# A change to a kernel

A Trainium2 kernel in Tile for eight cores. Each change is traced through the code before it is run; then its result is given, and at the end why.

## The inputs

From the reference program:

~~~python
kernel_name = 'mk_prb_d1_jaxref_r8_29ecdc'
_drawn_inputs = setup_float32
def setup_float32(seed: int=0):
    np.random.seed(seed)
    _w = jnp.asarray
    def _L0_attn_setup():
        import jax, jax.numpy as jnp
        import numpy as np
        B, T, C, H = (2, 256, 128, 16)
        D = C // H
        def _alibi_slopes(n_heads):
            return 2.0 ** (-(8.0 / n_heads) * jnp.arange(1, n_heads + 1, dtype=jnp.float32))
        key = jax.random.key(0)
        k1, k2, k3 = jax.random.split(key, 3)
        return {'x': jax.random.normal(k1, (B, T, C), dtype=jnp.float32), 'w_attn': jax.random.normal(k2, (C, 3 * C), dtype=jnp.float32) * 0.02, 'b_attn': jnp.zeros((3 * C,), dtype=jnp.float32), 'w_proj': jax.random.normal(k3, (C, C), dtype=jnp.float32) * 0.02, 'b_proj': jnp.zeros((C,), dtype=jnp.float32)}
    _L0_attn_in = _L0_attn_setup()
    def _L0_ffn_setup():
        import jax, jax.numpy as jnp
        import numpy as np
        E, H, I = (8, 128, 512)
        B, S = (4, 256)
        key = jax.random.key(0)
        k0, k1, k2, k3 = jax.random.split(key, 4)
        s = 0.02
        return {'hidden_states': jax.random.normal(k0, (B, S, H), dtype=jnp.float32), 'w1': jax.random.normal(k1, (E, H, I), dtype=jnp.float32) * s, 'b1': jnp.zeros((E, I), dtype=jnp.float32), 'w2': jax.random.normal(k2, (E, I, H), dtype=jnp.float32) * s, 'b2': jnp.zeros((E, H), dtype=jnp.float32), 'wr': jax.random.normal(k3, (H, E), dtype=jnp.float32) * s, 'br': jnp.zeros((E,), dtype=jnp.float32)}
    _L0_ffn_in = _L0_ffn_setup()
    _d = {'L0_attn_x': _L0_attn_in['x'], 'L0_attn_w_attn': _L0_attn_in['w_attn'], 'L0_attn_b_attn': _L0_attn_in['b_attn'], 'L0_attn_w_proj': _L0_attn_in['w_proj'], 'L0_attn_b_proj': _L0_attn_in['b_proj'], 'L0_ffn_w1': _L0_ffn_in['w1'], 'L0_ffn_b1': _L0_ffn_in['b1'], 'L0_ffn_w2': _L0_ffn_in['w2'], 'L0_ffn_b2': _L0_ffn_in['b2'], 'L0_ffn_wr': _L0_ffn_in['wr'], 'L0_ffn_br': _L0_ffn_in['br']}
    _x0 = _d['L0_attn_x']
    _d['L0_attn_x'] = jax.random.normal(jax.random.fold_in(jax.random.key(0), 1), (8, 512, 128), dtype=_x0.dtype)
    del _x0
    return _d
def setup_float32(seed=0):
    import zlib
    import numpy as np
    out = dict(_drawn_inputs(seed))
    spreads = {'L0_attn_b_attn': (0.0, 0.382),
     'L0_attn_b_proj': (0.0, 0.1),
     'L0_ffn_b1': (0.0, 0.631),
     'L0_ffn_b2': (0.0, 0.1),
     'L0_ffn_br': (0.0, 0.1)}
    factors = {'L0_attn_w_attn': 3.866}
    for name, (base, spread) in spreads.items():
        noise = np.random.default_rng([zlib.crc32(name.encode()), seed]).standard_normal(out[name].shape)
        drawn = base * np.exp(spread * noise) if base else spread * noise
        out[name] = jnp.asarray(drawn.astype(out[name].dtype))
    for name, factor in factors.items():
        out[name] = (out[name] * factor).astype(out[name].dtype)
    return out
def setup_inputs():
    return {k: jnp.asarray(v).astype(jnp.bfloat16) for k, v in setup_float32(0).items()}
~~~

## The kernel

This version passes the check below.

~~~python
import ml_dtypes
import numpy as np
import concourse.bass as bass
from concourse import mybir
from concourse.replica_groups import (
    PhysicalAddress,
    get_dma_mask_from_physical,
    logical_to_physical_core_id,
)
BF = mybir.dt.bfloat16
F16 = mybir.dt.float16
F32 = mybir.dt.float32
I32 = mybir.dt.int32
U32 = mybir.dt.uint32
AF = mybir.ActivationFunctionType
OP = mybir.AluOpType
AX = mybir.AxisListType
ET = mybir.EngineType
T, C, H, D = 512, 128, 16, 8
E, I = 8, 512
W = 64
ND = 7
NW = E + ND
S = NW * W
SC = float(1.0 / np.sqrt(8.0))
NF = 34
BIG = 1024.0
def input_shard_spec():
    return {"L0_attn_x": (("core_a", "core_b", "hbm"), None, None)}
def _bf(a):
    return np.asarray(a, dtype=np.float32).astype(ml_dtypes.bfloat16)
def _consts():
    p = np.arange(128)
    cb = np.zeros((128, 400), np.float32)
    cb[:, 0:128] = np.eye(128)
    cb[:, 128:256] = p[:, None] < p[None, :]
    cb[:, 256:384] = 1.0
    for h in range(H):
        lim = 71.0 - 32.0 * 2.0 ** (-(8.0 / H) * (h + 1))
        cb[8 * h : 8 * h + 8, 384 + h] = 1000 * SC / lim
    cf = np.zeros((128, 144), np.float32)
    cf[:, 80:144] = (np.arange(8)[None, :] <= np.arange(8)[:, None]).reshape(1, 64)
    cf[:, 0:8] = p[:, None] + 128 * np.arange(8)[None, :]
    cf[:, 8:16] = np.arange(8)[None, :]
    cf[:, 16:24] = 64 * np.arange(8)[None, :]
    cf[:, 24:80] = np.tile(64.0 * (1 + np.arange(7)), 8)[None, :]
    pos = np.arange(T)
    r = np.arange(1, 16)
    feat = np.zeros((NF, T + 2), np.float32)
    feat[0, 0:T] = 1.0
    feat[1, 0:T] = pos - pos % 2
    feat[2, 0:T] = pos % 2
    feat[3:18, 0:T] = pos[None, :] // 32 == r[:, None]
    feat[18:33, 0:T] = -BIG * (pos[None, :] // 32 < r[:, None])
    feat[33, 0:T] = 1.0
    feat[0, T] = 1.0
    feat[33, T + 1] = 1.0
    aug = np.zeros((NF - 1, 2, 4, 4, 32), np.float32)
    for h in range(H):
        g, j = divmod(h, 4)
        s = 2.0 ** (-(8.0 / H) * (h + 1)) * np.sqrt(8.0)
        s1 = float(_bf(s))
        s2 = float(_bf(s - s1))
        s3 = float(_bf(s - s1 - s2))
        for i, v in enumerate((s1, s2, s3)):
            aug[0, 0, g, j, 8 + i] = v
            aug[0, 0, g, j, 11 + i] = v
            aug[1, 1, g, j, 8 + i] = 1.0
            aug[2, 1, g, j, 11 + i] = 1.0
        aug[1, 0, g, j, 14] = -1.0
        aug[0, 1, g, j, 14] = s1
        for i in range(15):
            aug[3 + i, 1, g, j, 15 + i] = 1.0
            aug[18 + i, 0, g, j, 15 + i] = 1.0
    es = np.zeros((8, 512), np.float32)
    for e in range(8):
        es[e, 64 * e : 64 * e + 64] = 1.0
    ft = np.einsum("rap,rt->pat", aug[1:, :, 0].reshape(NF - 2, 2, 128), feat[1 : NF - 1, 0:T])
    return _bf(cb), cf, _bf(feat), _bf(aug.reshape(NF - 1, 1024)), _bf(es), _bf(ft)
def kernel(tc, ins, outs):
    nc = tc.nc
    x = ins["L0_attn_x"]
    out = outs[0]
    cb_n, cf_n, feat_n, aug_n, es_n, ft_n = _consts()
    cb_d = nc.inline_tensor(cb_n, name="c_bf")
    cf_d = nc.inline_tensor(cf_n, name="c_f32")
    feat_d = nc.inline_tensor(feat_n, name="c_feat")
    aug_d = nc.inline_tensor(aug_n, name="c_aug")
    es_d = nc.inline_tensor(es_n, name="c_es")
    ft_d = nc.inline_tensor(ft_n.reshape(128, 1024), name="c_ft")
    mult, add, sub = OP.mult, OP.add, OP.subtract
    tri_of = lambda c: c[:, 80:144].rearrange("p (e i) -> p e i", i=8)
    with (
        tc.sbuf_pool(name="sb", bufs=1) as sb,
        tc.sbuf_pool(name="pp", bufs=8) as pp,
        tc.psum_pool(name="ps", bufs=1) as ps,
        tc.manual_schedule(engines={ET.PE, ET.Activation, ET.DVE}),
    ):
        def t(shape, dt, name):
            return sb.tile(shape, dt, name=name)
        def misc(shape, dt, name):
            return ps.tile(shape, dt, name=name, tag="misc", bufs=2)
        nc.scalar.preload_act_table_set("natural_log_exp_and_others")
        xs = t([128, 4, 128], BF, "xs")
        nc.sync.dma_start(out=xs[:], in_=x[0].rearrange("(p k) c -> p k c", k=4))
        cb = t([128, 400], BF, "cb")
        nc.scalar.dma_start(out=cb[:], in_=cb_d[:, :])
        wa = t([128, 384], BF, "wa")
        nc.sync.dma_start(out=wa[:], in_=ins["L0_attn_w_attn"][:, :])
        wr = t([128, 8], BF, "wr")
        nc.sync.dma_start(out=wr[:], in_=ins["L0_ffn_wr"][:, :])
        ident, ustr, ones = cb[:, 0:128], cb[:, 128:256], cb[:, 256:384]
        lim = cb[:, 384:400]
        wu = t([128, 512], BF, "wu")
        nc.vector.memset(wu[:].bitcast(U32), 0)
        eps = t([128, 1], F32, "eps")
        nc.vector.memset(eps[:], 1e-5)
        augl = t([128, 2, 4, 4, 32], BF, "augl")
        nc.vector.memset(augl[:].rearrange("r a g j d -> r (a g j d)").bitcast(U32), 0)
        feat = t([128, T + 2], BF, "feat")
        nc.vector.memset(feat[:].bitcast(U32), 0)
        nc.scalar.dma_start(out=feat[0:NF], in_=feat_d[:, :])
        nc.scalar.dma_start(
            out=augl[0 : NF - 1].rearrange("r a g j d -> r (a g j d)"), in_=aug_d[:, :]
        )
        ba = ins["L0_attn_b_attn"]
        nc.sync.dma_start(
            out=augl[NF - 1 : NF, :, :, :, 0:8].rearrange("r a g j d -> r (a g j) d"),
            in_=ba[0:256].rearrange("(r n d) -> r n d", r=1, d=8),
        )
        wqk = t([128, 2, 4, 4, 32], BF, "wqk")
        nc.gpsimd.memset(wqk[:].rearrange("p a g j d -> p (a g j d)").bitcast(U32), 0)
        nc.gpsimd.tensor_copy(
            out=wqk[:, :, :, :, 0:8].rearrange("p a g j d -> p (a g j) d"),
            in_=wa[:, 0:256].rearrange("p (n d) -> p n d", d=8),
        )
        bcol = t([128, 3], BF, "bcol")
        nc.sync.dma_start(out=bcol[:], in_=ba[:].rearrange("(a p) -> p a", p=128))
        v = t([128, 4, 16, 32], BF, "v")
        nc.gpsimd.memset(v[:].rearrange("p k h d -> p (k h d)").bitcast(U32), 0)
        nc.gpsimd.memset(v[:].rearrange("p k h d -> p (k h) d")[:, :, 8:9], 1.0)
        cf = t([128, 144], F32, "cf")
        nc.sync.dma_start(out=cf[:], in_=cf_d[:, :])
        iop, io8, e64 = cf[:, 0:8], cf[:, 8:16], cf[:, 16:24]
        thr = cf[:, 24:80].rearrange("p (e i) -> p e i", i=7)
        ft = t([128, 2, T], BF, "ft")
        nc.sync.dma_start(out=ft[:].rearrange("p a t -> p (a t)"), in_=ft_d[:, :])
        brb = t([128, 8], BF, "brb")
        nc.gpsimd.dma_start(out=brb[:], in_=ins["L0_ffn_br"][:].partition_broadcast(128))
        wp = t([128, 128], BF, "wp")
        nc.sync.dma_start(out=wp[:], in_=ins["L0_attn_w_proj"][:, :])
        w1s = t([128, 8, 512], BF, "w1s")
        w2s = t([128, 8, 4, 128], BF, "w2s")
        nc.sync.dma_start(out=w1s[:], in_=ins["L0_ffn_w1"].rearrange("e h i -> h e i"))
        nc.sync.dma_start(
            out=w2s[:], in_=ins["L0_ffn_w2"].rearrange("e (p k) c -> p e k c", k=4)
        )
        e8 = t([128, S], BF, "e8")
        nc.gpsimd.memset(e8[:, 0:512].bitcast(U32), 0)
        nc.gpsimd.dma_start(out=e8[0:8, 0:512], in_=es_d[:, :])
        b1s = t([128, 512], BF, "b1s")
        nc.gpsimd.memset(b1s[:].bitcast(U32), 0)
        nc.gpsimd.dma_start(out=b1s[0:8, :], in_=ins["L0_ffn_b1"][:, :])
        b2s = t([128, 128], BF, "b2s")
        nc.gpsimd.memset(b2s[:].bitcast(U32), 0)
        nc.gpsimd.dma_start(out=b2s[0:8, :], in_=ins["L0_ffn_b2"][:, :])
        bpb = t([128, 128], BF, "bpb")
        nc.gpsimd.dma_start(out=bpb[:], in_=ins["L0_attn_b_proj"][:].partition_broadcast(128))
        iot = t([128, S], F16, "iot")
        nc.gpsimd.iota(
            iot[:], pattern=[[1, S]], base=0, channel_multiplier=0,
            allow_small_or_imprecise_dtypes=True,
        )
        ones16 = t([128, 128], F16, "ones16")
        nc.gpsimd.memset(ones16[:], 1.0)
        id16 = t([128, 128], F16, "id16")
        nc.gpsimd.tensor_copy(out=id16[:], in_=ident)
        xb = t([128, 4, 128], F32, "xb")
        band = t([128, 896], F32, "band")
        nc.gpsimd.memset(band[:], 0.0)
        nc.gpsimd.affine_select(
            out=band[:], in_=band[:], pattern=[[-1, 896]], compare_op=OP.is_ge, fill=-1e30,
            base=384, channel_multiplier=1,
        )
        st = t([128, 4, 6], F32, "st")
        mv = t([128, 4, 2], F32, "mv")
        for k in range(4):
            nc.vector.bn_stats(out=st[:, k, :], in_=xs[:, k, :])
        for k in range(4):
            nc.vector.bn_aggr(out=mv[:, k, :], in_=st[:, k, :])
        lnv = t([128, 4], F32, "lnv")
        rstd = t([128, 4], F32, "rstd")
        def warm(n, tag="misc"):
            wu_ps = ps.tile([128, 512], F32, name="wu_ps", tag=tag, bufs=2)
            for i in range(n):
                nc.tensor.matmul(
                    wu_ps[:], lhsT=wu[:, 0:128], rhs=wu[:], start=True, stop=True
                )
        def aug_mm(dst, a, g):
            nc.tensor.matmul(
                dst, lhsT=augl[:, a, g].rearrange("r j d -> r (j d)"), rhs=feat[:, 0:T],
                start=True, stop=False,
            )
        def w_mm(dst, a, g, rhs, start):
            nc.tensor.matmul(
                dst, lhsT=wqk[:, a, g].rearrange("p j d -> p (j d)"), rhs=rhs,
                start=start, stop=True,
            )
        bc8 = [128, 4, 8]
        m8 = t([128, 4, 8], F32, "m8")
        msk = t([128, 4, 8], BF, "msk")
        gate = t([128, 4], F32, "gate")
        ge = t([128, 4], F32, "ge")
        lg = t(bc8, F32, "lg")
        ix = t(bc8, U32, "ix")
        def route_logits():
            l1 = t(bc8, F32, "l1")
            nc.vector.tensor_tensor(
                out=l1[:], in0=mv[:, :, 0:1].to_broadcast(bc8),
                in1=rt_ps[:, 4:5, :].to_broadcast(bc8), op=mult,
            )
            nc.vector.tensor_tensor(out=l1[:], in0=rt_ps[:, 0:4, :], in1=l1[:], op=sub)
            nc.vector.tensor_tensor(
                out=l1[:], in0=l1[:], in1=rstd[:].unsqueeze(2).to_broadcast(bc8), op=mult
            )
            nc.vector.tensor_tensor(
                out=lg[:], in0=l1[:], in1=brb[:].unsqueeze(1).to_broadcast(bc8), op=add
            )
        def route_max():
            for k in range(4):
                nc.vector.max(out=m8[:, k, :], in_=lg[:, k, :])
            for k in range(4):
                nc.vector.max_index(out=ix[:, k, :], in_max=m8[:, k, :], in_values=lg[:, k, :])
        def route_mask():
            ef = t([128, 4], F32, "ef")
            nc.vector.tensor_copy(out=ef[:], in_=ix[:, :, 0])
            gt = t([128, 4], F32, "gt")
            nc.vector.tensor_tensor(out=gt[:], in0=m8[:, :, 1], in1=m8[:, :, 0], op=sub)
            nc.vector.tensor_tensor(
                out=msk[:], in0=io8.unsqueeze(1).to_broadcast(bc8),
                in1=ef[:].unsqueeze(2).to_broadcast(bc8), op=OP.is_equal,
            )
            nc.scalar.activation(out=ge[:], in_=gt[:], func=AF.Exp)
        def gates():
            nc.vector.tensor_scalar(out=ge[:], in0=ge[:], scalar1=1.0, scalar2=None, op0=add)
            nc.vector.reciprocal(out=gate[:], in_=ge[:])
        babs = t([128, 2], F32, "babs")
        limb = t([128, 16], F32, "limb")
        def bias_bound():
            nc.vector.tensor_reduce(
                out=babs[:], in_=bcol[:, 0:2].unsqueeze(2), axis=AX.X, op=OP.max,
                apply_absolute_value=True,
            )
            nc.vector.tensor_scalar(
                out=limb[:], in0=lim, scalar1=babs[:, 1:2], scalar2=None, op0=mult
            )
        warm(5, "y")
        xT_ps = misc([128, 512], BF, "xT_ps")
        for k in range(4):
            nc.tensor.transpose(xT_ps[:, k * 128 : k * 128 + 128], xs[:, k, :], ident)
        nc.scalar.activation(out=lnv[:], in_=mv[:, :, 1], func=AF.Ln, bias=eps[:])
        nc.scalar.activation(out=rstd[:], in_=lnv[:], func=AF.Exp, scale=-0.5)
        xT = t([128, 512], BF, "xT")
        nc.scalar.activation(out=xT[:], in_=xT_ps[:], func=AF.Copy)
        warm(3, "y")
        rt_ps = misc([128, 5, 8], F32, "rt_ps")
        for k in range(4):
            nc.tensor.matmul(
                rt_ps[:, k, :], lhsT=xT[:, k * 128 : k * 128 + 128], rhs=wr[:],
                start=True, stop=True,
            )
        nc.tensor.matmul(rt_ps[:, 4, :], lhsT=ones, rhs=wr[:], start=True, stop=True)
        pq0 = [ps.tile([128, 512], F32, name=f"pq0{a}", tag="sc", bufs=2) for a in range(2)]
        for a in (1, 0):
            aug_mm(pq0[a][:], a, 0)
        xn = t([128, 4, 128], BF, "xn")
        xnT = t([128, 512], BF, "xnT")
        xn_v = xnT[:].rearrange("p (a k) -> p a k", k=4)
        for h in range(2):
            xnT_ps = ps.tile([128, 2, 128], BF, name="xnT_ps", tag="y" if h else "misc", bufs=2)
            for k in (2 * h, 2 * h + 1):
                nc.vector.tensor_scalar(
                    out=xn[:, k, :], in0=xs[:, k, :], scalar1=mv[:, k, 0:1],
                    scalar2=rstd[:, k : k + 1], op0=sub, op1=mult,
                )
                nc.tensor.transpose(xnT_ps[:, k % 2, :], xn[:, k, :], ident)
            dst, src = xn_v[:, :, 2 * h : 2 * h + 2], xnT_ps[:].rearrange("p k a -> p a k")
            if h == 0:
                nc.scalar.activation(out=dst, in_=src, func=AF.Copy)
            else:
                route_logits()
                bias_bound()
                nc.vector.tensor_copy(out=dst, in_=src)
        route_max()
        ck = [ps.tile([128, 512], F32, name=f"ck{a}", tag="y", bufs=2) for a in range(2)]
        mx = [t([128, 1], F32, f"mx{a}") for a in range(2)]
        qk = t([128, 4, 2, 512], BF, "qk")
        for a in (1, 0):
            nc.tensor.matmul(
                ck[a][:], lhsT=wa[:, a * 128 : a * 128 + 128], rhs=xnT[:], start=True, stop=True
            )
            w_mm(pq0[a][:], a, 0, xnT[:], False)
            nc.scalar.activation(out=qk[:, 0, a], in_=pq0[a][:], func=AF.Copy)
            nc.vector.tensor_reduce(
                out=mx[a][:], in_=ck[a][:], axis=AX.X, op=OP.max, apply_absolute_value=True
            )
        bnr = t([128, 16], BF, "bnr")
        nc.vector.scalar_tensor_tensor(
            out=bnr[:], in0=lim, scalar=mx[1][:], in1=limb[:], op0=mult, op1=add
        )
        bnl = t([128, 1], BF, "bnl")
        nc.vector.tensor_tensor(out=bnl[:], in0=mx[0][:], in1=babs[:, 0:1], op=add)
        col_ps = misc([128, 2, 4, 2], F32, "col_ps")
        for i in range(2):
            for g in range(4):
                for a in range(2):
                    nc.tensor.matmul(
                        col_ps[:, i, g, a : a + 1],
                        lhsT=augl[:, a, g].rearrange("r j d -> r (j d)"),
                        rhs=feat[:, T + i : T + i + 1], start=True, stop=True,
                    )
        cols = t([128, 2, 4, 2], F32, "cols")
        nc.scalar.activation(out=cols[:], in_=col_ps[:], func=AF.Copy)
        route_mask()
        esc = t([128, 1], F32, "esc")
        safe = t([128, 1], F32, "safe")
        xnS = t([128, 512], BF, "xnS")
        col = t([128, 4, 2], F32, "col")
        def bound():
            bnd_ps = misc([128, 16], F32, "bnd_ps")
            nc.tensor.matmul(
                bnd_ps[:], lhsT=bnl[:].to_broadcast([128, 128]), rhs=bnr[:], start=True, stop=True
            )
            junk = t([128, 16], F32, "junk")
            nc.vector.tensor_scalar(
                out=junk[:], in0=bnd_ps[:], scalar1=1.0, scalar2=SC, op0=OP.is_le, op1=mult,
                accum_out=esc[:],
            )
            nc.vector.tensor_scalar(
                out=junk[:], in0=bnd_ps[:], scalar1=1.0, scalar2=1.0, op0=OP.is_le, op1=mult,
                accum_out=safe[:],
            )
            nc.vector.tensor_scalar(
                out=xnS[:], in0=xnT[:], scalar1=safe[:], scalar2=None, op0=mult
            )
            nc.vector.scalar_tensor_tensor(
                out=col[:], in0=cols[:, 1], scalar=safe[:], in1=cols[:, 0], op0=mult, op1=add
            )
        def values():
            vp = misc([128, 4, 128], F32, "vp")
            for k in range(4):
                nc.tensor.matmul(
                    vp[:, k, :], lhsT=xnT[:, k * 128 : k * 128 + 128], rhs=wa[:, 256:384],
                    start=True, stop=True,
                )
            nc.vector.tensor_copy(
                out=v[:, :, :, 0:8], in_=vp[:].rearrange("p k (h d) -> p k h d", d=8)
            )
        def project(g):
            for a in range(2):
                pq = misc([128, 512], F32, "pq")
                w_mm(pq[:], a, g, xnT[:] if a else xnS[:], True)
                nc.vector.scalar_tensor_tensor(
                    out=qk[:, g, a], in0=pq[:], scalar=col[:, g, a : a + 1], in1=ft[:, a],
                    op0=add, op1=add,
                )
        def proj_bias():
            bv_ps = misc([128, 128], F32, "bv_ps")
            nc.tensor.matmul(
                bv_ps[:], lhsT=bcol[:, 2:3].to_broadcast([128, 128]), rhs=wp[:],
                start=True, stop=True,
            )
            bvb = t([128, 128], F32, "bvb")
            nc.vector.tensor_tensor(out=bvb[:], in0=bv_ps[:], in1=bpb[:], op=add)
            nc.gpsimd.tensor_tensor(
                out=xb[:], in0=xs[:], in1=bvb[:].unsqueeze(1).to_broadcast([128, 4, 128]), op=add
            )
        dl = t([128, 8], F32, "dl")
        ewr = t([128, 7], F32, "ewr")
        slot = t([128, 4], F32, "slot")
        w1d = t([128, ND, 512], BF, "w1d")
        w2d = t([128, ND, 512], BF, "w2d")
        rkt = t([128, 5, 8], F32, "rkt")
        def ranks():
            rk = misc([128, 5, 8], F32, "rk")
            nc.tensor.matmul(
                rk[:, 0:4, :], lhsT=ustr, rhs=msk[:], start=True, stop=False, skip_group_check=True
            )
            for k in range(4):
                nc.tensor.matmul(
                    rk[:, k + 1 : 5, :], lhsT=ones,
                    rhs=msk[:, k : k + 1, :].to_broadcast([128, 4 - k, 8]),
                    start=False, stop=(k == 3), skip_group_check=True,
                )
            nc.vector.tensor_copy(out=rkt[:], in_=rk[:])
        def windows():
            cmp = t([128, 8, 7], F32, "cmp")
            nc.vector.tensor_tensor(
                out=cmp[:], in0=rkt[:, 4, :].unsqueeze(2).to_broadcast([128, 8, 7]), in1=thr,
                op=OP.is_gt,
            )
            wend = t([128, 8], F32, "wend")
            ext = t([128, 8], F32, "ext")
            nc.vector.tensor_reduce(out=ext[:], in_=cmp[:], axis=AX.X, op=add)
            cum = t([128, 8, 8], F32, "cum")
            nc.vector.tensor_tensor(
                out=cum[:], in0=ext[:].unsqueeze(1).to_broadcast([128, 8, 8]), in1=tri_of(cf),
                op=mult,
            )
            nc.vector.tensor_reduce(out=wend[:], in_=cum[:], axis=AX.X, op=add)
            ew = t([128, 7, 8], F32, "ew")
            nc.vector.tensor_tensor(
                out=ew[:], in0=wend[:].unsqueeze(1).to_broadcast([128, 7, 8]),
                in1=io8[:, 0:7].unsqueeze(2).to_broadcast([128, 7, 8]), op=OP.is_le,
            )
            nc.vector.tensor_reduce(out=ewr[:], in_=ew[:], axis=AX.X, op=add)
            nc.vector.tensor_scalar(
                out=ewr[:], in0=ewr[:], scalar1=7.0, scalar2=None, op0=OP.min
            )
            ewi = t([128, 7], I32, "ewi")
            nc.vector.tensor_copy(out=ewi[:], in_=ewr[:])
            _, regs = nc.values_load_multi_w_load_instructions(
                ewi[0:1, :], engines=[ET.SP], min_val=0, max_val=7,
                skip_runtime_bounds_check_because="clamped to 0..7 above",
            )
            for w in range(ND):
                nc.sync.dma_start(
                    out=w1d[:, w, :],
                    in_=ins["L0_ffn_w1"][bass.ds(regs[w], 1), :, :].rearrange("e h i -> h (e i)"),
                )
                nc.sync.dma_start(
                    out=w2d[:, w, :],
                    in_=ins["L0_ffn_w2"][bass.ds(regs[w], 1), :, :].rearrange(
                        "e (p k) c -> p (e k c)", k=4
                    ),
                )
            nc.vector.tensor_tensor(out=dl[:], in0=wend[:], in1=ext[:], op=sub)
            nc.vector.tensor_scalar(
                out=dl[:], in0=dl[:], scalar1=64.0, scalar2=448.0, op0=mult, op1=add
            )
            nc.vector.tensor_tensor(out=dl[:], in0=dl[:], in1=e64, op=sub)
            sel = t(bc8, F32, "sel")
            nc.vector.tensor_scalar(
                out=sel[:], in0=rkt[:, 0:4, :], scalar1=64.0, scalar2=None, op0=OP.is_ge
            )
            nc.vector.tensor_tensor(
                out=sel[:], in0=sel[:], in1=dl[:].unsqueeze(1).to_broadcast(bc8), op=mult
            )
            nc.vector.tensor_tensor(
                out=sel[:], in0=sel[:], in1=e64.unsqueeze(1).to_broadcast(bc8), op=add
            )
            nc.vector.tensor_tensor(out=sel[:], in0=rkt[:, 0:4, :], in1=sel[:], op=add)
            nc.vector.tensor_tensor(out=sel[:], in0=sel[:], in1=msk[:], op=mult)
            nc.vector.tensor_reduce(out=slot[:], in_=sel[:], axis=AX.X, op=add)
        def dyn_onehot():
            nc.vector.tensor_scalar(
                out=e8[:, 512:S].rearrange("e (w s) -> e w s", s=64),
                in0=ewr[:].unsqueeze(2).to_broadcast([128, 7, 64]),
                scalar1=iop[:, 0:1], scalar2=None, op0=OP.is_equal,
            )
        pm = t([128, 4, S], BF, "pm")
        dg = t([128, 4, 128], F16, "dg")
        slb = t([128, 512], F16, "slb")
        ptm = t([128, 8, 512], BF, "ptm")
        xg = t([128, S], BF, "xg")
        mT = t([128, 512], BF, "mT")
        def gather_matrix(i):
            lo, hi = ((0, 512), (512, S))[i]
            for k in range(4):
                nc.vector.tensor_scalar(
                    out=pm[:, k, lo:hi], in0=iot[:, lo:hi], scalar1=slot[:, k : k + 1],
                    scalar2=None, op0=OP.is_equal,
                )
        def gather(i):
            lo, hi = ((0, 512), (512, S))[i]
            xg_ps = misc([128, 512], F32, "xg_ps")
            for k in range(4):
                nc.tensor.matmul(
                    xg_ps[:, 0 : hi - lo], lhsT=xn[:, k, :], rhs=pm[:, k, lo:hi],
                    start=(k == 0), stop=(k == 3),
                )
            nc.vector.tensor_copy(out=xg[:, lo:hi], in_=xg_ps[:, 0 : hi - lo])
        def slot_diag():
            for k in range(4):
                nc.vector.tensor_scalar(
                    out=dg[:, k, :], in0=id16[:], scalar1=slot[:, k : k + 1], scalar2=None, op0=mult
                )
        def slots_bc():
            sl_ps = misc([128, 512], F32, "sl_ps")
            nc.tensor.matmul(
                sl_ps[:], lhsT=ones16[:], rhs=dg[:].rearrange("p k c -> p (k c)"),
                start=True, stop=True,
            )
            nc.vector.tensor_copy(out=slb[:], in_=sl_ps[:])
        def scatter_matrix(js):
            for j in js:
                nc.vector.tensor_scalar(
                    out=ptm[:, j, :], in0=slb[:], scalar1=iop[:, j : j + 1], scalar2=None,
                    op0=OP.is_equal,
                )
        def mask_T():
            m_ps = misc([128, 512], BF, "m_ps")
            for k in range(4):
                nc.tensor.transpose(m_ps[0:8, k * 128 : k * 128 + 128], msk[:, k, :], ident)
            nc.vector.memset(mT[:].bitcast(U32), 0)
            nc.vector.tensor_copy(out=mT[0:8, :], in_=m_ps[0:8, :])
        hs = t([128, NW, 4, 64], BF, "hs")
        y2 = t([128, 8, 128], BF, "y2")
        def w1c(w, k):
            src = w1s[:, w, :] if w < E else w1d[:, w - E, :]
            return src[:, k::4]
        def w2c(w, k):
            return w2s[:, w, k, :] if w < E else w2d[:, w - E, k * 128 : k * 128 + 128]
        def up(h_ps, w0, nw):
            per = 512 // (nw * 64)
            for k in range(4):
                nc.tensor.matmul(
                    h_ps[:, k, 0:nw, :], lhsT=b1s[:, k::4],
                    rhs=e8[:, w0 * 64 : (w0 + nw) * 64].rearrange("e (w s) -> e w s", s=64),
                    start=(k % per == 0), stop=False, skip_group_check=True,
                )
            for w in range(w0, w0 + nw):
                for k in range(4):
                    nc.tensor.matmul(
                        h_ps[:, k, w - w0, :], lhsT=w1c(w, k), rhs=xg[:, w * 64 : w * 64 + 64],
                        start=False, stop=True, skip_group_check=True,
                    )
        def act(h_ps, w0, nw):
            nc.scalar.activation(
                out=hs[:, w0 : w0 + nw].rearrange("p w k s -> p k w s"),
                in_=h_ps[:, :, 0:nw, :], func=AF.Gelu,
            )
        def down(w0, nw, tag):
            y2p = ps.tile([128, 2, 128], F32, name="y2p", tag=tag, bufs=2)
            for w in range(w0, w0 + nw, 2):
                for k in range(4):
                    for o, ww in ((0, w), (64, w + 1)):
                        if ww < w0 + nw:
                            nc.tensor.matmul(
                                y2p[o : o + 64, (w - w0) // 2, :], lhsT=hs[:, ww, k, :],
                                rhs=w2c(ww, k), start=(k == 0), stop=(k == 3),
                                skip_group_check=True,
                            )
            j0 = w0 // 2
            if nw % 2 == 0:
                nc.vector.tensor_copy(
                    out=y2[:, j0 : j0 + nw // 2, :], in_=y2p[:, 0 : nw // 2, :]
                )
            else:
                if nw > 1:
                    nc.vector.tensor_copy(
                        out=y2[:, j0 : j0 + nw // 2, :], in_=y2p[:, 0 : nw // 2, :]
                    )
                nc.vector.tensor_copy(
                    out=y2[0:64, j0 + nw // 2, :], in_=y2p[0:64, nw // 2, :]
                )
        def load_flag():
            flag = t([1, 1], I32, "flag")
            nc.vector.tensor_copy(out=flag[:], in_=safe[0:1, :])
            _, regs = nc.values_load_multi_w_load_instructions(
                flag[:], engines=[ET.PE, ET.Activation, ET.DVE], min_val=0, max_val=1,
                skip_runtime_bounds_check_because="the flag is 0 or 1",
            )
            return regs[0]
        def exact_attention():
            for g in range(4):
                qe = t([128, 2, 512], BF, "qe")
                for a in range(2):
                    pe = ps.tile([128, 512], F32, name="pe", tag="y", bufs=2)
                    aug_mm(pe[:], a, g)
                    w_mm(pe[:], a, g, xnT[:], False)
                    nc.vector.tensor_copy(out=qe[:, a], in_=pe[:])
                for qt in range(4):
                    n = qt * 128 + 128
                    ye = ps.tile([128, 128], F32, name="ye", tag="y", bufs=2)
                    for jp in range(2):
                        se = ps.tile([128, 2, 512], F32, name="se", tag="sc", bufs=2)
                        for i in range(2):
                            o = 32 * (2 * jp + i)
                            nc.tensor.matmul(
                                se[:, i, 0:n], lhsT=qe[o : o + 15, 0, qt * 128 : n],
                                rhs=qe[o : o + 15, 1, 0:n], start=True, stop=True,
                            )
                        sf = t([128, 2, 512], F32, "sf")
                        nc.vector.scalar_tensor_tensor(
                            out=sf[:, :, 0:n], in0=se[:, :, 0:n], scalar=SC,
                            in1=band[:, 384 - qt * 128 : 512].unsqueeze(1).to_broadcast([128, 2, n]),
                            op0=mult, op1=add,
                        )
                        top = t([128, 2], F32, "top")
                        nc.vector.tensor_reduce(
                            out=top[:], in_=sf[:, :, 0:n], axis=AX.X, op=OP.max
                        )
                        nc.vector.tensor_tensor(
                            out=sf[:, :, 0:n], in0=sf[:, :, 0:n],
                            in1=top[:].unsqueeze(2).to_broadcast([128, 2, n]), op=sub,
                        )
                        pr_e = t([128, 2, 512], BF, "pr_e")
                        nc.scalar.activation(out=pr_e[:, :, 0:n], in_=sf[:, :, 0:n], func=AF.Exp)
                        tr = ps.tile([128, 2, 4, 128], BF, name="tr", tag="y", bufs=2)
                        for i in range(2):
                            for kb in range(qt + 1):
                                nc.tensor.transpose(
                                    tr[:, i, kb], pr_e[:, i, kb * 128 : kb * 128 + 128], ident
                                )
                        te = t([128, 2, 4, 128], BF, "te")
                        nc.vector.tensor_copy(out=te[:, :, 0 : qt + 1], in_=tr[:, :, 0 : qt + 1])
                        for i in range(2):
                            j = 2 * jp + i
                            for kb in range(qt + 1):
                                nc.tensor.matmul(
                                    ye[32 * j : 32 * j + 32, :], lhsT=v[:, kb, 4 * g + j, :],
                                    rhs=te[:, i, kb], start=(kb == 0), stop=(kb == qt),
                                    skip_group_check=True,
                                )
                    nc.vector.tensor_copy(out=yt[:, g, qt * 128 : n], in_=ye[:])
                if g < 3:
                    normalize(g, "y")
        yt = t([128, 4, 512], BF, "yt")
        yn = t([128, 4, 4, 4, 8], BF, "yn")
        kbs_of = ((0,), (1,), (2, 3))
        def scores(u):
            g, r = divmod(u, 6)
            kbs, jp = kbs_of[r // 2], r % 2
            n = sum((4 - kb) * 128 for kb in kbs)
            s_ps = ps.tile([128, 2, 512], F32, name="s_ps", tag="sc", bufs=2)
            col = 0
            for kb in kbs:
                nn = (4 - kb) * 128
                for i in range(2):
                    o = 32 * (2 * jp + i)
                    nc.tensor.matmul(
                        s_ps[:, i, col : col + nn],
                        lhsT=qk[o : o + 30, g, 1, kb * 128 : kb * 128 + 128],
                        rhs=qk[o : o + 30, g, 0, kb * 128 : 512],
                        start=True, stop=True,
                    )
                col += nn
            if u == 0:
                bound()
            p = pp.tile([128, 2, 512], BF, name="p")
            nc.scalar.activation(
                out=p[:, :, 0:n], in_=s_ps[:, :, 0:n], func=AF.Exp,
                scale=esc[:] if g == 0 else SC,
            )
            if len(kbs) == 1:
                nc.gpsimd.affine_select(
                    out=p[:, :, 0:128], in_=p[:, :, 0:128], pattern=[[0, 2], [1, 128]],
                    compare_op=OP.is_ge, fill=0.0, base=0, channel_multiplier=-1,
                )
            else:
                for c in (0, 256):
                    nc.gpsimd.affine_select(
                        out=p[:, :, c : c + 128], in_=p[:, :, c : c + 128],
                        pattern=[[0, 2], [1, 128]],
                        compare_op=OP.is_ge, fill=0.0, base=0, channel_multiplier=-1,
                    )
            return p
        def pv(n, pts, yp):
            g, r = divmod(n, 3)
            col = 0
            for kb in kbs_of[r]:
                nn = (4 - kb) * 128
                for j in range(4):
                    nc.tensor.matmul(
                        yp[32 * j : 32 * j + 32, kb * 128 : 512],
                        lhsT=v[:, kb, 4 * g + j, :],
                        rhs=pts[j // 2][:, j % 2, col : col + nn],
                        start=(kb == 0), stop=(kb == 3), skip_group_check=True,
                    )
                col += nn
        def unload(g, yp):
            nc.vector.tensor_copy(out=yt[:, g, :], in_=yp[:])
        def normalize(g, tag):
            yq = ps.tile([128, 4, 4, 32], BF, name="yq", tag=tag, bufs=2)
            for k in range(4):
                nc.tensor.transpose(
                    yq[:, k].rearrange("p j d -> p (j d)"), yt[:, g, k * 128 : k * 128 + 128], ident
                )
            rec = t([128, 4, 4, 1], F32, "rec")
            nc.vector.reciprocal(out=rec[:], in_=yq[:, :, :, 8:9])
            nc.vector.tensor_tensor(
                out=yn[:, :, g], in0=yq[:, :, :, 0:8],
                in1=rec[:].to_broadcast([128, 4, 4, 8]), op=mult,
            )
        hA = []
        flags = []
        def early_up(i):
            h = misc([128, 4, 2, 64], F32, "hA")
            up(h, 2 * i, 2)
            hA.append(h)
        fill = {
            (0, 1): [values, ranks, lambda: warm(3)],
            (1, 0): [lambda: project(1)],
            (1, 1): [lambda: warm(2), windows, gates],
            (2, 1): [lambda: pv_of((0, 1)), lambda: flags.append(load_flag()), proj_bias, lambda: warm(1)],
            (3, 1): [lambda: project(2), lambda: gather_matrix(0), slot_diag],
            (4, 1): [lambda: pv_of((2, 3))],
            (5, 1): [slots_bc, lambda: gather(0), lambda: gather_matrix(1)],
            (6, 1): [lambda: pv_of((4, 5))],
            (7, 1): [lambda: project(3), lambda: normalize(0, "misc"), lambda: scatter_matrix(range(0, 2))],
            (8, 1): [lambda: pv_of((6, 7)), lambda: scatter_matrix(range(2, 4))],
            (9, 1): [lambda: gather(1), lambda: normalize(1, "misc"), mask_T, dyn_onehot],
            (10, 1): [lambda: pv_of((8, 9)), lambda: scatter_matrix(range(4, 8))],
            (11, 0): [lambda: early_up(0)],
            (11, 1): [lambda: normalize(2, "misc"), lambda: early_up(1)],
        }
        pts, acc = {}, None
        def pv_of(ns):
            nonlocal acc
            for n in ns:
                g, r = divmod(n, 3)
                if r == 0:
                    acc = ps.tile([128, 512], F32, name="yp", tag="y", bufs=2)
                pv(n, pts.pop(n), acc)
                if r == 2:
                    unload(g, acc)
        for n in range(12):
            pair = []
            for i in range(2):
                pair.append(scores(2 * n + i))
                pts[n] = pair
                for f in fill.get((n, i), ()):
                    f()
        def up_act(w0, nw):
            h = ps.tile([128, 4, 4, 64], F32, name="h_ps", tag="sc", bufs=2)
            up(h, w0, nw)
            act(h, w0, nw)
        def up_act2(w0, nw, tag):
            h = ps.tile([128, 4, 2, 64], F32, name="hA", tag=tag, bufs=2)
            up(h, w0, nw)
            act(h, w0, nw)
        pv_of((10, 11))
        with tc.If(flags[0] == 0):
            exact_attention()
        act(hA[0], 0, 2)
        act(hA[1], 2, 2)
        up_act(4, 4)
        up_act(8, 4)
        down(0, 4, "misc")
        normalize(3, "y")
        up_act2(12, 2, "y")
        down(4, 4, "misc")
        up_act2(14, 1, "y")
        yT_ps = misc([128, 512], BF, "yT_ps")
        for k in range(4):
            nc.tensor.transpose(
                yT_ps[:, k * 128 : k * 128 + 128], yn[:, k].rearrange("p g j d -> p (g j d)"), ident
            )
        yT = t([128, 512], BF, "yT")
        nc.vector.tensor_copy(out=yT[:], in_=yT_ps[:])
        mo = ps.tile([128, 4, 128], F32, name="mo", tag="sc", bufs=2)
        for k in range(4):
            nc.tensor.matmul(
                mo[:, k, :], lhsT=mT[:, k * 128 : k * 128 + 128], rhs=b2s[:],
                start=(k == 0), stop=False, skip_group_check=True,
            )
        def scatter(js):
            for k in range(4):
                for j in js:
                    np_ = 128 if j < 7 else 64
                    nc.tensor.matmul(
                        mo[:, k, :], lhsT=ptm[0:np_, j, k * 128 : k * 128 + 128],
                        rhs=y2[0:np_, j, :], start=False, stop=(j == 7), skip_group_check=True,
                    )
        scatter((0, 1))
        down(8, 4, "misc")
        pr = ps.tile([128, 4, 128], F32, name="pr", tag="y", bufs=2)
        for k in range(4):
            nc.tensor.matmul(pr[:, k, :], lhsT=yT[:, k::4], rhs=wp[:], start=True, stop=True)
        xa = t([128, 4, 128], F32, "xa")
        nc.vector.tensor_tensor(out=xa[:], in0=pr[:], in1=xb[:], op=add)
        scatter((2, 3))
        down(12, 3, "misc")
        scatter((4, 5))
        scatter((6, 7))
        mine = t([128, 4, 128], BF, "mine")
        for k in range(4):
            nc.vector.scalar_tensor_tensor(
                out=mine[:, k, :], in0=mo[:, k, :], scalar=gate[:, k : k + 1], in1=xa[:, k, :],
                op0=mult, op1=add,
            )
        every = t([128, 8, 512], BF, "every")
        nc.gpsimd.memset(every[:].rearrange("p r f -> p (r f)").bitcast(U32), 0)
        with tc.collective(replica_groups=[list(range(8))], shared_outs=[every[:]], sems=2) as cc:
            for arm in tc.SwitchCoreId([ET.Pool]):
                base = arm.logical - arm.logical % 8
                phys = [logical_to_physical_core_id(base + r, arm.node_id_4) for r in range(8)]
                root = PhysicalAddress.from_phys(phys[0])
                rank = arm.logical % 8
                for i in range(2):
                    cc.remote_dma(
                        every[:, rank, i * 256 : i * 256 + 256],
                        mine[:, 2 * i : 2 * i + 2].rearrange("p k c -> p (k c)"),
                        remote_sem=cc.sems[i], pid=root.pnc, routing_id=root.rid,
                        dma_engine_mask=get_dma_mask_from_physical(phys[rank], phys[0]),
                    )
                if rank == 0:
                    total = sum(
                        get_dma_mask_from_physical(q, phys[0]).bit_count() for q in phys
                    )
                    for i in range(2):
                        cc.wait_inc(cc.sems[i], total, acquire=[every[:, :, i * 256 : i * 256 + 256]])
        ov = out[:, :, :].rearrange("b (p k) c -> p b (k c)", k=4)
        for i in range(2):
            nc.sync.dma_start(
                out=ov[:, :, i * 256 : i * 256 + 256], in_=every[:, :, i * 256 : i * 256 + 256]
            )
~~~

## The check

Each version is built for the chip and then run in the instruction-level simulator with its race detector on. The run must end, and the outputs must be finite and agree with the reference within bounds. A version can fail by a data race, a semaphore race, a deadlock, NaN or inf, wrong values, a read of memory that it has not written, or a refusal by the build. The simulator fills memory that was never written with NaN and refuses most reads of bytes that still belong to an earlier tile. Tile gives a tile its slot at its first write; tiles of one tag take their slots in the order in which the code first writes them, while other ready work may be reordered; a deadlock over slots is found when the kernel is built.

## Change 1, to the kernel above

~~~diff
--- before.py
+++ after.py
@@ -554,6 +554,23 @@
                 nc.vector.tensor_copy(
                     out=y2[0:64, j0 + nw // 2, :], in_=y2p[0:64, nw // 2, :]
                 )
+        yt = t([128, 4, 512], BF, "yt")
+        yn = t([128, 4, 4, 4, 8], BF, "yn")
+        yT = t([128, 512], BF, "yT")
+        xa = t([128, 4, 128], F32, "xa")
+        def transpose_y(tag):
+            yT_ps = ps.tile([128, 512], BF, name="yT_ps", tag=tag, bufs=2)
+            for k in range(4):
+                nc.tensor.transpose(
+                    yT_ps[:, k * 128 : k * 128 + 128], yn[:, k].rearrange("p g j d -> p (g j d)"),
+                    ident,
+                )
+            nc.vector.tensor_copy(out=yT[:], in_=yT_ps[:])
+        def project_out(tag):
+            pr = ps.tile([128, 4, 128], F32, name="pr", tag=tag, bufs=2)
+            for k in range(4):
+                nc.tensor.matmul(pr[:, k, :], lhsT=yT[:, k::4], rhs=wp[:], start=True, stop=True)
+            nc.vector.tensor_tensor(out=xa[:], in0=pr[:], in1=xb[:], op=add)
         def load_flag():
             flag = t([1, 1], I32, "flag")
             nc.vector.tensor_copy(out=flag[:], in_=safe[0:1, :])
@@ -614,10 +631,9 @@
                                     skip_group_check=True,
                                 )
                     nc.vector.tensor_copy(out=yt[:, g, qt * 128 : n], in_=ye[:])
-                if g < 3:
-                    normalize(g, "y")
-        yt = t([128, 4, 512], BF, "yt")
-        yn = t([128, 4, 4, 4, 8], BF, "yn")
+                normalize(g, "y")
+            transpose_y("y")
+            project_out("y")
         kbs_of = ((0,), (1,), (2, 3))
         def scores(u):
             g, r = divmod(u, 6)
@@ -731,8 +747,6 @@
             up(h, w0, nw)
             act(h, w0, nw)
         pv_of((10, 11))
-        with tc.If(flags[0] == 0):
-            exact_attention()
         act(hA[0], 0, 2)
         act(hA[1], 2, 2)
         up_act(4, 4)
@@ -742,13 +756,7 @@
         up_act2(12, 2, "y")
         down(4, 4, "misc")
         up_act2(14, 1, "y")
-        yT_ps = misc([128, 512], BF, "yT_ps")
-        for k in range(4):
-            nc.tensor.transpose(
-                yT_ps[:, k * 128 : k * 128 + 128], yn[:, k].rearrange("p g j d -> p (g j d)"), ident
-            )
-        yT = t([128, 512], BF, "yT")
-        nc.vector.tensor_copy(out=yT[:], in_=yT_ps[:])
+        transpose_y("misc")
         mo = ps.tile([128, 4, 128], F32, name="mo", tag="sc", bufs=2)
         for k in range(4):
             nc.tensor.matmul(
@@ -765,15 +773,13 @@
                     )
         scatter((0, 1))
         down(8, 4, "misc")
-        pr = ps.tile([128, 4, 128], F32, name="pr", tag="y", bufs=2)
-        for k in range(4):
-            nc.tensor.matmul(pr[:, k, :], lhsT=yT[:, k::4], rhs=wp[:], start=True, stop=True)
-        xa = t([128, 4, 128], F32, "xa")
-        nc.vector.tensor_tensor(out=xa[:], in0=pr[:], in1=xb[:], op=add)
+        project_out("y")
         scatter((2, 3))
         down(12, 3, "misc")
         scatter((4, 5))
         scatter((6, 7))
+        with tc.If(flags[0] == 0):
+            exact_attention()
         mine = t([128, 4, 128], BF, "mine")
         for k in range(4):
             nc.vector.scalar_tensor_tensor(
~~~

### Trace

1. The diff, hunk by hunk.
- Hunk 1: the `t(...)` calls for `yt`, `yn`, `yT`, `xa` move up. `transpose_y(tag)` (PSUM `yT_ps`, 1 KiB, then `yT`) and `project_out(tag)` (PSUM `pr`, 2 KiB, then `xa`) become functions.
- Hunk 2: in `exact_attention`, `normalize(g, "y")` runs for g = 0..3, then `transpose_y("y")` and `project_out("y")`. The old `yt`/`yn` lines go.
- Hunk 3: the `tc.If(flags[0] == 0)` block after `pv_of((10, 11))` goes.
- Hunk 4: the inline transpose becomes `transpose_y("misc")`.
- Hunk 5: the inline projection becomes `project_out("y")`. The `If` returns after `scatter((6, 7))`, before `mine`.

2. Names. `exact_attention` uses `transpose_y`, `project_out`, `yt` and `yn`, all bound above it, and `normalize`, defined below it. The call comes after every `def`, so the closures resolve. `xb` is bound near the top and written by `proj_bias`, which fill (2,1) calls. `xa` and `yT` are each made by one `t(...)` call, so both writers of either name write the same tile. Closed.

3. PSUM space. `misc` has 2 slots of 2 KiB. `sc` has 2 slots sized by `[128, 2, 512]` F32, 4 KiB each. `y` has 2 slots of 2 KiB. Together that is 2 + 4 + 2 = 8 banks. `yT_ps` (512 × 2 B) and `pr` (4 × 128 × 4 B) each fit one `y` slot. No SBUF tile is added. Closed.

4. Question: can the moved block obtain its `sc` slots? At the new place `mo` is live, because `mine` reads it after the block; in the old place `mo` did not exist yet.
The `sc` order before the block is `up_act(4, 4)`, `up_act(8, 4)`, `mo`. `mo` takes a slot freed by a Gelu read, and the other slot is freed by the other Gelu read. First trip (g=0, qt=0, jp=0): `se` takes that slot, matmuls fill it, and `sf` reads it on DVE, which is its last use.
Trip jp=1: the next `se` needs a slot. `mo` still owns one, and the first `se` gives up the other after the `sf` read, which precedes the second `se` in code order and depends on nothing later. The last trip (g=3, qt=3, jp=1) is the same. A strict rotation would demand the slot of `mo` and lock, but slots come from a free pool. The code confirms this in tag `y`: `ye` stays live while two `tr` tiles are made one after the other, which with strict rotation would put the second `tr` on the slot of `ye`. Result: one slot suffices, with less overlap and no cycle.

5. Tag `y` inside the block. Per g: `pe` twice, each freed by its copy to `qe`. Per qt: `ye` plus `tr`, two live at most. After qt=3, `ye` is freed by the copy into `yt`. Then `normalize` takes `yq`, freed after `rec` and `yn` are computed. After g=3 come `yT_ps`, freed by the copy to `yT`, then `pr`, freed by the add into `xa`. On entry, the outer `pr` ends with its `xa` add, before the block. Two slots are enough on every trip.

6. Do accumulation groups collide? `scatter((6, 7))` issues `stop=(j == 7)` for each k, so every matmul into `mo` is issued before the block. `se` uses `start=True`, and the Trainium skill (PSUM page) says this clears written-bits only in the bank written; `se` lies in the other `sc` slot. Clearing bits would leave the data of `mo` intact in any case. `mo` survives.

7. Row tiles. `se[:, 0]` and `se[:, 1]` come from rows o = 0 and 32 for jp=0 and 64 and 96 for jp=1. The PSUM page warns about different row tiles in one bank. Within a trip, i=0 and i=1 fall in different 2 KiB banks. With a single slot, jp=1 reuses the banks of jp=0, but its first write follows the DVE read of the first `se`, which itself follows those matmuls. The last scatter has 64 rows and writes `mo`; the next PE write, `aug_mm`, goes to a `y` bank. No conflict.

8. Values when the flag is 1. The block is skipped. `yt` comes from `unload(0..3)`. `normalize` for 0, 1, 2 runs in the fills and `normalize(3, "y")` after `down(0, 4, "misc")`. `transpose_y("misc")` then `project_out("y")` give `xa`. The arithmetic is that of the old text.

9. Values when the flag is 0. The outer path makes a provisional `xa`; the block then rewrites `yt[:, g, ...]` for all qt, `yn[:, :, g]` for all four g (hence the dropped `if g < 3`), `yT` and `xa`. `project_out` reads `xb`, not `xa`, so the residual is not added twice. `mine` reads `xa` after the block and gets the exact result.
Question: do provisional g=3 values reach NaN or inf, now that they are normalized too? With `safe` = 0, `xnS` is 0 and `col` is `cols[:, 0]`, so the bias part vanishes from the query and the score is the ALiBi and block-mask term alone. The diagonal exponent is about 0, so the denominator in column 8 is about 1 or more (`v[..., 8:9]` is 1.0). It is finite.

10. Inputs read later than before. `xnT`, `augl`, `feat`, `wqk`, `v`, `band` and `ident` sit in `sb` under separate names, with no second tile sharing their tags. `rec` is shared by several `normalize` calls; each one's last read is the `yn` multiply just after it. No stale bytes.

11. Ordering. The block's work is on PE, ACT and DVE, the same three for which `load_flag` loads the value. Rewrites of `yn`, `yT`, `yt` after outer PE reads are tracked accesses to the same tiles. `xb` comes from GpSimd, but the outer `project_out` on DVE has already read it. `mine` reads `mo` after PE work that precedes the block, so the dependency does not hang on the branch being taken. Semaphores around the branch are generated, as for the old block, whose `yt` writes also fed later PE reads. No hand-written wait went with the removed lines.

12. Activation tables. `AF.Exp` in the block now follows `AF.Gelu`, whereas the old block ran while the exponential set was active. The ScalarE page warns that a function missing from the active set gives wrong numbers without a fault, but also that the back end puts a load before each activation that needs one; the tables page says loads are placed per block. The printed code has no manual switch for the existing Exp-to-Gelu change either. No ACT instruction follows the branch in program order, so neither outcome leaves a later activation with a wrong set. The cost is time only.

13. Weighing. The riskiest new access is `se` taking an `sc` slot while `mo` holds the other; the `sf` read, coming before the next `se`, closes it. Second is Exp after Gelu in a conditional block, which rests on automatic table loads. Third is the override of `xa`, closed because both paths write one tile ahead of `mine`. No fault was found; the forecast is a pass.

Verdict before the run: it passes the check (chance of passing: 86 in 100).

### Result

The version deadlocked.

~~~text
concourse.bass_interp.DeadlockException: Deadlock detected!
Tile se_964 (needed by I-953, BassTileConditionalBlock from kernel.py::781) is waiting for a slot of tag 'sc' of pool 'ps' (bufs=2); only 1 of that tag's slots is held (by mo_877), but this control-flow block can't start until as many are free as its body uses.
If the tiles on a line above must be live at the same time, raise bufs= for their tag or give some of them another tag.
Core 0, ins I-1803, InstTensorScalarPtr from kernel.py::785 deadlocked waiting for instruction I-1801, InstTensorTensor from kernel.py::573 to complete in instruction I-1803
Core 0, ins I-1803, InstTensorScalarPtr from kernel.py::785 deadlocked waiting for instruction I-953, BassTileConditionalBlock from kernel.py::781 to start in instruction I-1803
Core 0, ins I-1804, InstTensorScalarPtr from kernel.py::785 deadlocked waiting for instruction I-1801, InstTensorTensor from kernel.py::573 to complete in instruction I-1804
Core 0, ins I-1804, InstTensorScalarPtr from kernel.py::785 deadlocked waiting for instruction I-1803, InstTensorScalarPtr from kernel.py::785 to start in instruction I-1804
Core 0, ins I-1805, InstTensorScalarPtr from kernel.py::785 deadlocked waiting for instruction I-1804, InstTensorScalarPtr from kernel.py::785 to start in instruction I-1805
Core 0, ins I-1806, InstTensor
~~~

## Trying a fix

The message says that `se_964`, needed by conditional block I-953, waits for a slot of tag `sc` with `bufs=2` while `mo_877` holds one. A control-flow block starts only when as many slots are free as its body uses, and the message shows that the one left is too few for the `se` tiles. The change moved `exact_attention()` behind `scatter((6, 7))`, so `mo` is live across it: `mine`, the `InstTensorScalarPtr` I-1803 to I-1805, reads it afterwards and waits for the block. That closes the cycle. The message is cut after I-1805. Both `sc` slots must be free at the block's start. The body uses only `y` and `sc`, so `mo`, exactly 2 KiB, can live in `misc`; the block keeps its new place without an extra copy.

~~~diff
--- before.py
+++ after.py
@@ -758,5 +758,5 @@
         up_act2(14, 1, "y")
         transpose_y("misc")
-        mo = ps.tile([128, 4, 128], F32, name="mo", tag="sc", bufs=2)
+        mo = misc([128, 4, 128], F32, "mo")
         for k in range(4):
             nc.tensor.matmul(
~~~

Both `sc` slots are free after the two `up_act` Gelu reads, and both `y` slots after the outer `project_out`. PSUM stays at 8 banks. The new risk is `misc`: `mo` keeps one slot, so `yT_ps`, `down(8, 4)` and `down(12, 3)` share the other, each freed by a DVE copy that waits for nothing later. That order has no cycle. A fault in the late branch that the deadlock hid remains possible, but less likely than a pass. Chance of passing: 88 in 100.

The patched version passed the check.

The pass confirms that the block starts once `mo` no longer holds an `sc` slot, and that the remaining `misc` slot serves the `down` tiles without a deadlock. It does not show behaviour on a chip, where the patched version was not run. The patch cures the fault for the check and keeps the block late. It gives up the second `misc` slot for overlap between the last `down` tiles; copying `mo` to SBUF before the `If` would be another way, not tried here. The printed message breaks off within the line of I-1806, not after the line of I-1805.

## Why change 1 failed

The message gives the rule for tag `sc`: this control-flow block can't start until as many slots are free as its body uses. A tile that lives across the block and that its body does not use must therefore leave that many free in its tag. Before the change the block ran right after `pv_of((10, 11))`, when `mo` did not exist. No live `sc` tile crossed it, and the live `hA` tiles were in `misc`, which the body does not use.

On a chip. The build stops while the instructions are being ordered, so no program exists and nothing reaches a chip.

The trace in hindsight. Step 4 went wrong. It looked at the right place, `mo` live in `sc` beside `se`, and concluded "one slot suffices, with less overlap and no cycle". Its evidence was the order of allocations inside the body: each `se` gives up its slot at the `sf` read. That assumes the body's slots are claimed tile by tile while `mo` stays live.

Its support from tag `y` was false too: a tile takes its slot at its first write, and `ye` is first written by the matmuls that follow the first `tr`, so strict rotation would put the second `tr` on the slot of the first `tr`, not on that of `ye`. A Tile `If` schedules everything inside as one discrete unit, so entry to the block needed its own check.

Step 11 noted that `mine` reads `mo` but did not ask what holding that slot does to the block's entry. Step 7's remark about running with a single slot rests on the same false premise, and step 13 repeats the finding. Step 5's count for `y` stands, since `pr` is released before entry, and the patched version passed with tag `y` unchanged.

To carry over. When a pool tile is live across a Tile `If` or another control-flow block, compare the slots left free in each tag the body uses with the body's whole need at entry, and check whether the live tile's last reader depends on the block.
